# A change to a kernel

A Trainium2 kernel in Tile for eight cores. Each change is traced through the code before it is run; then its result is given, and at the end why.

## The inputs

From the reference program:

~~~python
kernel_name = 'mk_seq_postln_d1_jaxref_r4_80ed1f'
_drawn_inputs = setup_float32
def setup_float32(seed: int=0):
    np.random.seed(seed)
    _w = jnp.asarray
    def _L0_attn_setup():
        import jax, jax.numpy as jnp
        import numpy as np
        N_HEADS = 16
        WINDOW = 128
        EPS = 1e-06
        NEG_INF = -1e+30
        def _l2norm(t):
            n = jnp.sqrt(jnp.sum(t * t, axis=-1, keepdims=True))
            return t / jnp.maximum(n, EPS)
        key = jax.random.key(0)
        ks = jax.random.split(key, 5)
        B, T, D = (2, 512, 256)
        scale = 1.0 / np.sqrt(D)
        return {'x': jax.random.normal(ks[0], (B, T, D), dtype=jnp.float32), 'Wq': jax.random.normal(ks[1], (D, D), dtype=jnp.float32) * scale, 'Wk': jax.random.normal(ks[2], (D, D), dtype=jnp.float32) * scale, 'Wv': jax.random.normal(ks[3], (D, D), dtype=jnp.float32) * scale, 'Wo': jax.random.normal(ks[4], (D, D), dtype=jnp.float32) * scale}
    _L0_attn_in = _L0_attn_setup()
    def _L0_ffn_setup():
        import jax, jax.numpy as jnp
        import numpy as np
        def _binarize(w):
            alpha = jax.lax.stop_gradient(jnp.mean(jnp.abs(w), axis=1, keepdims=True))
            bw = alpha * jnp.sign(w)
            return w + jax.lax.stop_gradient(bw - w)
        key = jax.random.key(0)
        k1, k2, k3, k4, k5 = jax.random.split(key, 5)
        D, H = (256, 1024)
        x = jax.random.normal(k1, (64, 196, D), dtype=jnp.float32)
        w1 = jax.random.normal(k2, (H, D), dtype=jnp.float32) * 0.02
        b1 = jax.random.normal(k3, (H,), dtype=jnp.float32) * 0.02
        w2 = jax.random.normal(k4, (D, H), dtype=jnp.float32) * 0.02
        b2 = jax.random.normal(k5, (D,), dtype=jnp.float32) * 0.02
        return {'x': x, 'w1': w1, 'b1': b1, 'w2': w2, 'b2': b2}
    _L0_ffn_in = _L0_ffn_setup()
    _d = {'L0_attn_x': _L0_attn_in['x'], 'L0_attn_Wq': _L0_attn_in['Wq'], 'L0_attn_Wk': _L0_attn_in['Wk'], 'L0_attn_Wv': _L0_attn_in['Wv'], 'L0_attn_Wo': _L0_attn_in['Wo'], 'L0_ffn_w1': _L0_ffn_in['w1'], 'L0_ffn_b1': _L0_ffn_in['b1'], 'L0_ffn_w2': _L0_ffn_in['w2'], 'L0_ffn_b2': _L0_ffn_in['b2']}
    _x0 = _d['L0_attn_x']
    _d['L0_attn_x'] = jax.random.normal(jax.random.fold_in(jax.random.key(0), 1), (1, 4096, 256), dtype=_x0.dtype)
    del _x0
    return _d
def setup_float32(seed=0):
    import zlib
    import numpy as np
    out = dict(_drawn_inputs(seed))
    spreads = {}
    factors = {'L0_ffn_b1': 8.0, 'L0_ffn_b2': 2.923}
    for name, (base, spread) in spreads.items():
        noise = np.random.default_rng([zlib.crc32(name.encode()), seed]).standard_normal(out[name].shape)
        drawn = base * np.exp(spread * noise) if base else spread * noise
        out[name] = jnp.asarray(drawn.astype(out[name].dtype))
    for name, factor in factors.items():
        out[name] = (out[name] * factor).astype(out[name].dtype)
    return out
def setup_inputs():
    return {k: jnp.asarray(v).astype(jnp.bfloat16) for k, v in setup_float32(0).items()}
~~~

## The kernel

This version passes the check below.

~~~python
import numpy as np
import ml_dtypes
import concourse.bass as bass
from concourse import mybir
BF = mybir.dt.bfloat16
F32 = mybir.dt.float32
ACT = mybir.ActivationFunctionType
ALU = mybir.AluOpType
AX = mybir.AxisListType
ALL = ("core_a", "core_b", "hbm")
def input_shard_spec():
    return {}
def _consts():
    bf = ml_dtypes.bfloat16
    p = np.arange(128)
    ident = np.eye(128, dtype=np.float32)
    blk = (p[:, None] // 16 == p[None, :] // 16).astype(np.float32)
    on_a = np.zeros((128, 32), np.float32)
    on_a[:, :16] = 1
    on_b = np.zeros((128, 32), np.float32)
    on_b[:, 16:] = 1
    ones = np.ones((128, 128), np.float32)
    c = np.concatenate([ident, blk, on_a, on_b, ones], 1).astype(bf)
    base = np.linspace(0.0, 1.0, 16, dtype=np.float32)
    slopes = np.power(np.float32(2.0), -(np.float32(8.0) * base)).astype(np.float64)
    col = np.arange(256)
    rel = 128 + p[:, None] - col[None, :]
    ok = (rel >= 0) & (rel < 128)
    m = np.exp(-slopes[None, :, None] * np.where(ok, rel, 0)[:, None, :]) * ok[:, None, :]
    lim = np.zeros((128, 2), np.float32)
    lim[:, 0] = np.where(p % 32 < 16, 1e6, 0.0)
    lim[:, 1] = np.where(p % 32 < 16, 0.0, 1e6)
    flag = np.ones((8, 128, 1), np.float32)
    flag[7] = 0
    return c, m.reshape(128, 16 * 256).astype(bf), lim, flag
def kernel(tc, ins, outs):
    nc = tc.nc
    x, out = ins["L0_attn_x"], outs[0]
    cn, mk, lm, fl = _consts()
    cn_d = nc.inline_tensor(cn, "c_pack")
    mk_d = nc.inline_tensor(mk, "c_mask")
    lm_d = nc.inline_tensor(lm, "c_lim")
    fl_d = nc.inline_tensor(fl, "c_flag")
    pid = nc.partition_id()
    xf = x.rearrange("a t d -> (a t) d")
    with (
        tc.sbuf_pool(name="sb", bufs=1) as sb,
        tc.sbuf_pool(name="wk", bufs=3) as wk,
        tc.psum_pool(name="ps", bufs=1) as ps,
    ):
        cpk = sb.tile([128, 448], BF, name="cpk")
        msk = sb.tile([128, 16, 256], BF, name="msk")
        lim = sb.tile([128, 2], F32, name="lim")
        flag = sb.tile([128, 1], F32, name="flag")
        x_sb = sb.tile([128, 5, 256], BF, name="x_sb")
        nc.sync.dma_start(
            out=x_sb[:, 0:4, :], in_=xf[bass.ds(pid * 512, 512), :].rearrange("(b p) d -> p b d", p=128)
        )
        nc.scalar.dma_start(out=cpk[:], in_=cn_d[:, :])
        w_sb = {}
        for nm in ("Wq", "Wk", "Wv", "Wo"):
            w_sb[nm] = sb.tile([128, 2, 256], BF, name="s_" + nm)
        nc.gpsimd.dma_start(out=w_sb["Wq"][:], in_=ins["L0_attn_Wq"].rearrange("(n p) d -> p n d", p=128))
        nc.sync.dma_start(out=x_sb[:, 4, :], in_=xf[bass.ds(((pid + 1) % 8) * 512, 128), :])
        nc.scalar.dma_start(out=w_sb["Wk"][:], in_=ins["L0_attn_Wk"].rearrange("(n p) d -> p n d", p=128))
        nc.gpsimd.dma_start(out=lim[:], in_=lm_d[:, :])
        nc.sync.dma_start(out=w_sb["Wv"][:], in_=ins["L0_attn_Wv"].rearrange("(n p) d -> p n d", p=128))
        nc.sync.dma_start(out=flag[:], in_=fl_d[bass.ds(pid, 1), :, :].rearrange("a p o -> (a p) o"))
        nc.sync.dma_start(out=msk[:], in_=mk_d[:, :].rearrange("p (h c) -> p h c", h=16))
        nc.sync.dma_start(out=w_sb["Wo"][:], in_=ins["L0_attn_Wo"].rearrange("(n p) d -> p n d", p=128))
        w1_sb = sb.tile([128, 8, 256], BF, name="w1_sb")
        w2_sb = sb.tile([128, 2, 1024], BF, name="w2_sb")
        b1_sb = sb.tile([8, 128], BF, name="b1_sb")
        b2_sb = sb.tile([1, 256], BF, name="b2_sb")
        nc.sync.dma_start(out=w1_sb[:], in_=ins["L0_ffn_w1"].rearrange("(n p) d -> p n d", p=128))
        nc.sync.dma_start(out=w2_sb[:], in_=ins["L0_ffn_w2"].rearrange("(n p) h -> p n h", p=128))
        nc.sync.dma_start(out=b1_sb[:], in_=ins["L0_ffn_b1"].rearrange("(n p) -> n p", p=128))
        nc.sync.dma_start(out=b2_sb[:], in_=ins["L0_ffn_b2"].rearrange("(o d) -> o d", o=1))
        ident = cpk[:, 0:128]
        blk = cpk[:, 128:256]
        on_ab = [cpk[:, 256:288], cpk[:, 288:320]]
        ones = cpk[:, 320:448]
        xT = sb.tile([128, 2, 640], BF, name="xT")
        for j in range(2):
            pt = ps.tile([128, 640], BF, tag="t", bufs=2, name="pt", padded_shape=[128, 1024])
            for b in range(5):
                nc.tensor.transpose(pt[:, b * 128 : b * 128 + 128], x_sb[:, b, j * 128 : j * 128 + 128], ident)
            nc.vector.tensor_copy(xT[:, j, :], pt[:])
        wT = {}
        def wtrans(nm, eng):
            t = sb.tile([128, 2, 256], BF, name="t_" + nm)
            pt = ps.tile([128, 2, 256], BF, tag="t", bufs=2, name="ptw", padded_shape=[128, 2, 512])
            for j in range(2):
                for n in range(2):
                    nc.tensor.transpose(
                        pt[:, j, n * 128 : n * 128 + 128], w_sb[nm][:, n, j * 128 : j * 128 + 128], ident
                    )
            if eng == "v":
                nc.vector.tensor_copy(t[:], pt[:])
            else:
                nc.scalar.copy(t[:], pt[:])
            wT[nm] = t
        wtrans("Wq", "s")
        wtrans("Wk", "s")
        wtrans("Wv", "v")
        qh = sb.tile([128, 2, 2, 512], BF, name="qh")
        kh = sb.tile([128, 2, 640], BF, name="kh")
        tiny = sb.tile([128, 1], F32, name="tiny")
        nc.vector.memset(tiny[:], 1e-19)
        for c in range(2):
            for nm, N in (("Wq", 512), ("Wk", 640)):
                pp = ps.tile([128, N], F32, tag="S", bufs=2, name="pp", padded_shape=[128, 1024])
                for lo in range(0, N, 512):
                    hi = min(N, lo + 512)
                    for j in range(2):
                        nc.tensor.matmul(
                            pp[:, lo:hi], wT[nm][:, j, c * 128 : c * 128 + 128], xT[:, j, lo:hi],
                            start=(j == 0), stop=(j == 1),
                        )
                sq = wk.tile([128, N], BF, tag="sq", name="sq")
                nc.scalar.activation(sq[:], pp[:], ACT.Square)
                pn = ps.tile([128, N], F32, tag="N", bufs=1, name="pn", padded_shape=[128, 1024])
                for lo in range(0, N, 512):
                    hi = min(N, lo + 512)
                    nc.tensor.matmul(pn[:, lo:hi], blk, sq[:, lo:hi], start=True, stop=True)
                ln = wk.tile([128, N], F32, tag="ln", name="ln")
                nc.scalar.activation(ln[:], pn[:], ACT.Ln, bias=tiny[:])
                r = wk.tile([128, N], F32, tag="r", name="r")
                nc.scalar.activation(r[:], ln[:], ACT.Exp, scale=-0.5)
                if nm == "Wq":
                    for a in range(2):
                        nc.vector.scalar_tensor_tensor(
                            qh[:, c, a, :], r[:], lim[:, a : a + 1], pp[:], op0=ALU.min, op1=ALU.mult
                        )
                else:
                    nc.vector.scalar_tensor_tensor(kh[:, c, :], r[:], 1e6, pp[:], op0=ALU.min, op1=ALU.mult)
        vp = sb.tile([128, 5, 8, 64], BF, name="vp")
        nc.gpsimd.memset(vp[:], 0.0)
        on4 = sb.tile([128, 2, 32], BF, name="on4")
        nc.vector.tensor_scalar(on4[:].rearrange("p a b -> p (a b)"), cpk[:, 256:320], flag[:], None, op0=ALU.mult)
        for b in range(5):
            pv = ps.tile([128, 256], F32, tag="t", bufs=2, name="pv", padded_shape=[128, 512])
            for j in range(2):
                nc.tensor.matmul(
                    pv[:], xT[:, j, b * 128 : b * 128 + 128], wT["Wv"][:, j, :], start=(j == 0), stop=(j == 1)
                )
            pvv = pv[:].rearrange("p (g a d) -> p g a d", a=2, d=16)
            for a in range(2):
                dst = vp[:, b, :, 48 * a : 48 * a + 16]
                if b < 4:
                    nc.vector.tensor_copy(dst, pvv[:, :, a, :])
                else:
                    nc.vector.tensor_scalar(dst, pvv[:, :, a, :], flag[:], None, op0=ALU.mult)
        wtrans("Wo", "v")
        On = sb.tile([128, 2, 512], BF, name="On")
        for c in range(2):
            po = ps.tile([128, 512], F32, tag="N", bufs=1, name="po", padded_shape=[128, 1024])
            pz = ps.tile([128, 512], F32, tag="t", bufs=2, name="pz")
            for half in range(2):
                for kb in (1, 2, 3, 0):
                    pS = ps.tile([128, 2, 2, 256], F32, tag="S", bufs=2, name="pS")
                    for gi in range(2):
                        g = half * 2 + gi
                        rows = slice(32 * g, 32 * g + 32)
                        if kb:
                            parts = [(kb, 0, 256, 128 * (kb - 1))]
                        else:
                            parts = [(0, 128, 256, 0), (4, 0, 128, 384)]
                        for (kk, lo, hi, q0) in parts:
                            nc.tensor.matmul(
                                pS[:, gi, :, lo:hi],
                                kh[rows, c, kk * 128 : kk * 128 + 128],
                                qh[rows, c, :, q0 : q0 + hi - lo],
                                start=True, stop=True,
                            )
                    ex = wk.tile([128, 4, 256], BF, tag="ex", name="ex")
                    nc.scalar.activation(ex[:], pS[:].rearrange("p g a q -> p (g a) q"), ACT.Exp)
                    pT = wk.tile([128, 4, 256], BF, tag="pT", name="pT")
                    h0 = c * 8 + half * 4
                    nc.vector.tensor_tensor(pT[:], ex[:], msk[:, h0 : h0 + 4, :], op=ALU.mult)
                    for gi in range(2):
                        g = half * 2 + gi
                        rows = slice(32 * g, 32 * g + 32)
                        for a in range(2):
                            if kb:
                                parts = [(kb, 0, 256, 128 * (kb - 1))]
                            else:
                                parts = [(0, 128, 256, 0), (4, 0, 128, 384)]
                            for (kk, lo, hi, q0) in parts:
                                st = kb == 1 and a == 0
                                en = kk == 4 and a == 1
                                nc.tensor.matmul(
                                    po[rows, q0 : q0 + hi - lo],
                                    vp[:, kk, c * 4 + g, 32 * a : 32 * a + 32],
                                    pT[:, gi * 2 + a, lo:hi],
                                    start=st, stop=en, skip_group_check=True, tile_position=(0, 32 * g),
                                )
                                nc.tensor.matmul(
                                    pz[rows, q0 : q0 + hi - lo],
                                    on4[:, a, :] if kk == 4 else on_ab[a],
                                    pT[:, gi * 2 + a, lo:hi],
                                    start=st, stop=en, skip_group_check=True, tile_position=(0, 32 * g),
                                )
            rz = wk.tile([128, 512], F32, tag="rz", name="rz")
            nc.vector.reciprocal(rz[:], pz[:])
            nc.vector.tensor_tensor(On[:, c, :], po[:], rz[:], op=ALU.mult)
        al1 = sb.tile([128, 8], F32, name="al1")
        nc.vector.tensor_reduce(al1[:], w1_sb[:], axis=AX.X, op=ALU.add, apply_absolute_value=True)
        nc.vector.tensor_scalar(al1[:], al1[:], 1.0 / 256, None, op0=ALU.mult)
        al2 = sb.tile([128, 2], F32, name="al2")
        nc.vector.tensor_reduce(al2[:], w2_sb[:], axis=AX.X, op=ALU.add, apply_absolute_value=True)
        nc.vector.tensor_scalar(al2[:], al2[:], 1.0 / 1024, None, op0=ALU.mult)
        dg2 = sb.tile([128, 2, 128], BF, name="dg2")
        for n in range(2):
            nc.vector.tensor_scalar(dg2[:, n, :], ident, al2[:, n : n + 1], None, op0=ALU.mult)
        w1T = sb.tile([128, 2, 1024], BF, name="w1T")
        for j in range(2):
            pt = ps.tile([128, 1024], BF, tag="t", bufs=2, name="pw1")
            for n in range(8):
                nc.tensor.transpose(pt[:, n * 128 : n * 128 + 128], w1_sb[:, n, j * 128 : j * 128 + 128], ident)
            nc.scalar.activation(w1T[:, j, :], pt[:], ACT.Sign)
        w2g = sb.tile([128, 2, 1024], BF, name="w2g")
        nc.scalar.activation(w2g[:], w2_sb[:], ACT.Sign)
        w2T = sb.tile([128, 8, 256], BF, name="w2T")
        for n2 in range(4):
            pt = ps.tile([128, 2, 256], F32, tag="t", bufs=2, name="pw2")
            for k in range(2):
                n = n2 * 2 + k
                for j in range(2):
                    nc.tensor.matmul(
                        pt[:, k, j * 128 : j * 128 + 128], w2g[:, j, n * 128 : n * 128 + 128], dg2[:, j, :],
                        start=True, stop=True,
                    )
            nc.vector.tensor_copy(w2T[:, n2 * 2 : n2 * 2 + 2, :], pt[:])
        b1T = sb.tile([128, 8], F32, name="b1T")
        pb = ps.tile([128, 8], BF, tag="t", bufs=2, name="pb", padded_shape=[128, 1024])
        nc.tensor.transpose(pb[:], b1_sb[:], ident[:8, :8])
        nc.vector.tensor_copy(b1T[:], pb[:])
        eps = sb.tile([128, 1], F32, name="eps")
        nc.vector.memset(eps[:], 1e-5)
        def layernorm(py, dst):
            st = wk.tile([128, 6], F32, tag="st", name="st")
            mv = wk.tile([128, 2], F32, tag="mv", name="mv")
            rs = wk.tile([128, 2], F32, tag="rs", name="rs")
            nc.vector.bn_stats(st[:], py)
            nc.vector.bn_aggr(mv[:], st[:])
            nc.scalar.activation(rs[:, 0:1], mv[:, 1:2], ACT.Ln, bias=eps[:])
            nc.scalar.activation(rs[:, 1:2], rs[:, 0:1], ACT.Exp, scale=-0.5)
            nc.vector.tensor_scalar(dst, py, mv[:, 0:1], rs[:, 1:2], op0=ALU.subtract, op1=ALU.mult)
        x1 = sb.tile([128, 4, 256], BF, name="x1")
        x1T = sb.tile([128, 2, 512], BF, name="x1T")
        for b in range(4):
            py = ps.tile([128, 256], F32, tag="t", bufs=2, name="py", padded_shape=[128, 512])
            for c in range(2):
                nc.tensor.matmul(py[:], On[:, c, b * 128 : b * 128 + 128], wT["Wo"][:, c, :], start=(c == 0), stop=False)
            nc.tensor.matmul(py[:], ident, x_sb[:, b, :], start=False, stop=True)
            layernorm(py[:], x1[:, b, :])
            pt = ps.tile([128, 2, 128], BF, tag="N", bufs=1, name="pxt", padded_shape=[128, 2, 1024])
            for j in range(2):
                nc.tensor.transpose(pt[:, j, :], x1[:, b, j * 128 : j * 128 + 128], ident)
            nc.vector.tensor_copy(x1T[:, :, b * 128 : b * 128 + 128], pt[:])
        hT = sb.tile([128, 8, 512], BF, name="hT")
        for n in range(8):
            ph = ps.tile([128, 512], F32, tag="S", bufs=2, name="ph", padded_shape=[128, 1024])
            for j in range(2):
                nc.tensor.matmul(
                    ph[:], w1T[:, j, n * 128 : n * 128 + 128], x1T[:, j, :], start=(j == 0), stop=(j == 1)
                )
            nc.scalar.activation(hT[:, n, :], ph[:], ACT.Gelu, bias=b1T[:, n : n + 1], scale=al1[:, n : n + 1])
        y = sb.tile([128, 4, 256], BF, name="y")
        for b in range(4):
            py = ps.tile([128, 256], F32, tag="t", bufs=2, name="py2", padded_shape=[128, 512])
            nc.tensor.matmul(py[:], ident, x1[:, b, :], start=True, stop=False)
            nc.tensor.matmul(py[:], ones[0:1, :], b2_sb[:], start=False, stop=False)
            for n in range(8):
                nc.tensor.matmul(
                    py[:], hT[:, n, b * 128 : b * 128 + 128], w2T[:, n, :], start=False, stop=(n == 7)
                )
            layernorm(py[:], y[:, b, :])
        every = sb.tile([128, 8, 1024], BF, name="every")
        with tc.collective(replica_groups=[list(range(8))], shared_outs=[every[:]], sems=1) as cc:
            (recv,) = cc.sems
            inc = cc.remote_dma_broadcast_einops(
                every[:], y[:].rearrange("p b d -> p (b d)"), remote_sem=recv, repeat="R p f -> S p R f"
            )
            cc.wait_inc(recv, inc, acquire=[every[:]])
        of = out.rearrange("a t d -> (a t) d").rearrange("(r b p) d -> p r b d", r=8, b=4)
        ev = every[:].rearrange("p r (b d) -> p r b d", b=4)
        for r2 in range(4):
            (nc.sync, nc.scalar)[r2 % 2].dma_start(
                out=of[:, r2 * 2 : r2 * 2 + 2, :, :], in_=ev[:, r2 * 2 : r2 * 2 + 2, :, :]
            )
~~~

## The check

Each version is built for the chip and then run in the instruction-level simulator with its race detector on. The run must end, and the outputs must be finite and agree with the reference within bounds. A version can fail by a data race, a semaphore race, a deadlock, NaN or inf, wrong values, a read of memory that it has not written, or a refusal by the build. The simulator fills memory that was never written with NaN and refuses most reads of bytes that still belong to an earlier tile. Tile gives a tile its slot at its first write; tiles of one tag take their slots in the order in which the code first writes them, while other ready work may be reordered; a deadlock over slots is found when the kernel is built.

## Change 1, to the kernel above

~~~diff
--- before.py
+++ after.py
@@ -4,29 +4,29 @@
 from concourse import mybir
 BF = mybir.dt.bfloat16
 F32 = mybir.dt.float32
+I32 = mybir.dt.int32
 ACT = mybir.ActivationFunctionType
 ALU = mybir.AluOpType
 AX = mybir.AxisListType
 ALL = ("core_a", "core_b", "hbm")
+GROUPS = [list(range(8))]
 def input_shard_spec():
-    return {}
+    return {"L0_ffn_w1": (ALL, None), "L0_ffn_w2": (None, ALL)}
 def _consts():
     bf = ml_dtypes.bfloat16
     p = np.arange(128)
     ident = np.eye(128, dtype=np.float32)
-    blk = (p[:, None] // 16 == p[None, :] // 16).astype(np.float32)
-    on_a = np.zeros((128, 32), np.float32)
-    on_a[:, :16] = 1
-    on_b = np.zeros((128, 32), np.float32)
-    on_b[:, 16:] = 1
-    ones = np.ones((128, 128), np.float32)
-    c = np.concatenate([ident, blk, on_a, on_b, ones], 1).astype(bf)
+    blk = (p[:, None] // 16 == np.arange(8)[None, :]).astype(np.float32)
+    ones = np.ones((128, 384), np.float32)
+    c = np.concatenate([ident, blk, ones], 1).astype(bf)
     base = np.linspace(0.0, 1.0, 16, dtype=np.float32)
     slopes = np.power(np.float32(2.0), -(np.float32(8.0) * base)).astype(np.float64)
-    col = np.arange(256)
-    rel = 128 + p[:, None] - col[None, :]
-    ok = (rel >= 0) & (rel < 128)
-    m = np.exp(-slopes[None, :, None] * np.where(ok, rel, 0)[:, None, :]) * ok[:, None, :]
+    col = np.arange(128)
+    m = np.zeros((128, 16, 2, 128))
+    for i in range(2):
+        rel = 128 * i + p[:, None] - col[None, :]
+        ok = (rel >= 0) & (rel < 128)
+        m[:, :, i, :] = np.exp(-slopes[None, :, None] * np.where(ok, rel, 0)[:, None, :]) * ok[:, None, :]
     lim = np.zeros((128, 2), np.float32)
     lim[:, 0] = np.where(p % 32 < 16, 1e6, 0.0)
     lim[:, 1] = np.where(p % 32 < 16, 0.0, 1e6)
@@ -41,51 +41,59 @@
     mk_d = nc.inline_tensor(mk, "c_mask")
     lm_d = nc.inline_tensor(lm, "c_lim")
     fl_d = nc.inline_tensor(fl, "c_flag")
-    pid = nc.partition_id()
+    pid = nc.sync.partition_id()
     xf = x.rearrange("a t d -> (a t) d")
     with (
         tc.sbuf_pool(name="sb", bufs=1) as sb,
         tc.sbuf_pool(name="wk", bufs=3) as wk,
         tc.psum_pool(name="ps", bufs=1) as ps,
     ):
-        cpk = sb.tile([128, 448], BF, name="cpk")
+        nc.scalar.preload_act_table_set("natural_log_exp_and_others")
+        cpk = sb.tile([128, 520], BF, name="cpk")
         msk = sb.tile([128, 16, 256], BF, name="msk")
         lim = sb.tile([128, 2], F32, name="lim")
         flag = sb.tile([128, 1], F32, name="flag")
         x_sb = sb.tile([128, 5, 256], BF, name="x_sb")
+        w_sb = {}
+        for nm in ("Wq", "Wk", "Wv", "Wo"):
+            w_sb[nm] = sb.tile([128, 2, 256], BF, name="s_" + nm)
+        w1_sb = sb.tile([128, 256], BF, name="w1_sb")
+        w2_sb = sb.tile([128, 2, 128], BF, name="w2_sb")
+        b1_sb = sb.tile([1, 1024], BF, name="b1_sb")
+        b2_sb = sb.tile([1, 256], BF, name="b2_sb")
+        def wld(eng, nm):
+            eng.dma_start(out=w_sb[nm][:], in_=ins["L0_attn_" + nm].rearrange("(n p) d -> p n d", p=128))
         nc.sync.dma_start(
             out=x_sb[:, 0:4, :], in_=xf[bass.ds(pid * 512, 512), :].rearrange("(b p) d -> p b d", p=128)
         )
+        nc.sync.dma_start(out=x_sb[:, 4, :], in_=xf[bass.ds(((pid + 1) % 8) * 512, 128), :])
         nc.scalar.dma_start(out=cpk[:], in_=cn_d[:, :])
-        w_sb = {}
-        for nm in ("Wq", "Wk", "Wv", "Wo"):
-            w_sb[nm] = sb.tile([128, 2, 256], BF, name="s_" + nm)
-        nc.gpsimd.dma_start(out=w_sb["Wq"][:], in_=ins["L0_attn_Wq"].rearrange("(n p) d -> p n d", p=128))
-        nc.sync.dma_start(out=x_sb[:, 4, :], in_=xf[bass.ds(((pid + 1) % 8) * 512, 128), :])
-        nc.scalar.dma_start(out=w_sb["Wk"][:], in_=ins["L0_attn_Wk"].rearrange("(n p) d -> p n d", p=128))
-        nc.gpsimd.dma_start(out=lim[:], in_=lm_d[:, :])
-        nc.sync.dma_start(out=w_sb["Wv"][:], in_=ins["L0_attn_Wv"].rearrange("(n p) d -> p n d", p=128))
+        wld(nc.gpsimd, "Wq")
+        wld(nc.scalar, "Wk")
+        nc.scalar.dma_start(out=lim[:], in_=lm_d[:, :])
+        wld(nc.sync, "Wv")
         nc.sync.dma_start(out=flag[:], in_=fl_d[bass.ds(pid, 1), :, :].rearrange("a p o -> (a p) o"))
         nc.sync.dma_start(out=msk[:], in_=mk_d[:, :].rearrange("p (h c) -> p h c", h=16))
-        nc.sync.dma_start(out=w_sb["Wo"][:], in_=ins["L0_attn_Wo"].rearrange("(n p) d -> p n d", p=128))
-        w1_sb = sb.tile([128, 8, 256], BF, name="w1_sb")
-        w2_sb = sb.tile([128, 2, 1024], BF, name="w2_sb")
-        b1_sb = sb.tile([8, 128], BF, name="b1_sb")
-        b2_sb = sb.tile([1, 256], BF, name="b2_sb")
-        nc.sync.dma_start(out=w1_sb[:], in_=ins["L0_ffn_w1"].rearrange("(n p) d -> p n d", p=128))
+        nc.sync.dma_start(out=w1_sb[:], in_=ins["L0_ffn_w1"][:, :])
         nc.sync.dma_start(out=w2_sb[:], in_=ins["L0_ffn_w2"].rearrange("(n p) h -> p n h", p=128))
-        nc.sync.dma_start(out=b1_sb[:], in_=ins["L0_ffn_b1"].rearrange("(n p) -> n p", p=128))
+        wld(nc.sync, "Wo")
+        nc.sync.dma_start(out=b1_sb[:], in_=ins["L0_ffn_b1"].rearrange("(o n) -> o n", o=1))
         nc.sync.dma_start(out=b2_sb[:], in_=ins["L0_ffn_b2"].rearrange("(o d) -> o d", o=1))
         ident = cpk[:, 0:128]
-        blk = cpk[:, 128:256]
-        on_ab = [cpk[:, 256:288], cpk[:, 288:320]]
-        ones = cpk[:, 320:448]
+        blk = cpk[:, 128:136]
+        ones = cpk[:, 136:520]
+        tiny = sb.tile([128, 1], F32, name="tiny")
+        nc.vector.memset(tiny[:], 1e-19)
+        eps = sb.tile([128, 1], F32, name="eps")
+        nc.vector.memset(eps[:], 1e-5)
+        wrm = sb.tile([128, 512], BF, name="wrm")
+        nc.vector.memset(wrm[:], 0.0)
+        v1 = sb.tile([128, 5, 16, 17], BF, name="v1")
+        nc.gpsimd.memset(v1[:, 0:4, :, 16:17], 1.0)
+        pw = ps.tile([128, 512], F32, tag="u", bufs=2, name="pw")
+        for _ in range(7):
+            nc.tensor.matmul(pw[:], wrm[:, 0:128], wrm[:], start=True, stop=True)
         xT = sb.tile([128, 2, 640], BF, name="xT")
-        for j in range(2):
-            pt = ps.tile([128, 640], BF, tag="t", bufs=2, name="pt", padded_shape=[128, 1024])
-            for b in range(5):
-                nc.tensor.transpose(pt[:, b * 128 : b * 128 + 128], x_sb[:, b, j * 128 : j * 128 + 128], ident)
-            nc.vector.tensor_copy(xT[:, j, :], pt[:])
         wT = {}
         def wtrans(nm, eng):
             t = sb.tile([128, 2, 256], BF, name="t_" + nm)
@@ -101,15 +109,19 @@
                 nc.scalar.copy(t[:], pt[:])
             wT[nm] = t
         wtrans("Wq", "s")
+        for j in range(2):
+            pt = ps.tile([128, 640], BF, tag="u", bufs=2, name="pt", padded_shape=[128, 1024])
+            for b in range(5):
+                nc.tensor.transpose(pt[:, b * 128 : b * 128 + 128], x_sb[:, b, j * 128 : j * 128 + 128], ident)
+            nc.vector.tensor_copy(xT[:, j, :], pt[:])
         wtrans("Wk", "s")
-        wtrans("Wv", "v")
         qh = sb.tile([128, 2, 2, 512], BF, name="qh")
         kh = sb.tile([128, 2, 640], BF, name="kh")
-        tiny = sb.tile([128, 1], F32, name="tiny")
-        nc.vector.memset(tiny[:], 1e-19)
         for c in range(2):
-            for nm, N in (("Wq", 512), ("Wk", 640)):
-                pp = ps.tile([128, N], F32, tag="S", bufs=2, name="pp", padded_shape=[128, 1024])
+            pq = ps.tile([128, 512], F32, tag="u", bufs=2, name="pq")
+            pk = ps.tile([128, 640], F32, tag="S", bufs=2, name="pk", padded_shape=[128, 1024])
+            sq = wk.tile([128, 1152], BF, tag="sq", name="sq")
+            for pp, nm, N, o in ((pq, "Wq", 512, 0), (pk, "Wk", 640, 512)):
                 for lo in range(0, N, 512):
                     hi = min(N, lo + 512)
                     for j in range(2):
@@ -117,176 +129,204 @@
                             pp[:, lo:hi], wT[nm][:, j, c * 128 : c * 128 + 128], xT[:, j, lo:hi],
                             start=(j == 0), stop=(j == 1),
                         )
-                sq = wk.tile([128, N], BF, tag="sq", name="sq")
-                nc.scalar.activation(sq[:], pp[:], ACT.Square)
-                pn = ps.tile([128, N], F32, tag="N", bufs=1, name="pn", padded_shape=[128, 1024])
-                for lo in range(0, N, 512):
-                    hi = min(N, lo + 512)
-                    nc.tensor.matmul(pn[:, lo:hi], blk, sq[:, lo:hi], start=True, stop=True)
-                ln = wk.tile([128, N], F32, tag="ln", name="ln")
-                nc.scalar.activation(ln[:], pn[:], ACT.Ln, bias=tiny[:])
-                r = wk.tile([128, N], F32, tag="r", name="r")
-                nc.scalar.activation(r[:], ln[:], ACT.Exp, scale=-0.5)
-                if nm == "Wq":
-                    for a in range(2):
-                        nc.vector.scalar_tensor_tensor(
-                            qh[:, c, a, :], r[:], lim[:, a : a + 1], pp[:], op0=ALU.min, op1=ALU.mult
-                        )
-                else:
-                    nc.vector.scalar_tensor_tensor(kh[:, c, :], r[:], 1e6, pp[:], op0=ALU.min, op1=ALU.mult)
-        vp = sb.tile([128, 5, 8, 64], BF, name="vp")
-        nc.gpsimd.memset(vp[:], 0.0)
-        on4 = sb.tile([128, 2, 32], BF, name="on4")
-        nc.vector.tensor_scalar(on4[:].rearrange("p a b -> p (a b)"), cpk[:, 256:320], flag[:], None, op0=ALU.mult)
+                nc.scalar.activation(sq[:, o : o + N], pp[:], ACT.Square)
+            pn = ps.tile([128, 72], F32, tag="t", bufs=2, name="pn", padded_shape=[128, 512])
+            for b in range(9):
+                nc.tensor.matmul(pn[:, b * 8 : b * 8 + 8], sq[:, b * 128 : b * 128 + 128], blk, start=True, stop=True)
+            ln = wk.tile([128, 72], F32, tag="ln", name="ln")
+            nc.scalar.activation(ln[:], pn[:], ACT.Ln, bias=tiny[:])
+            r = wk.tile([128, 72], BF, tag="r", name="r")
+            nc.scalar.activation(r[:], ln[:], ACT.Exp, scale=-0.5)
+            rq = ps.tile([128, 512], BF, tag="t", bufs=2, name="rq", padded_shape=[128, 1024])
+            rk = ps.tile([128, 640], BF, tag="t", bufs=2, name="rk", padded_shape=[128, 1024])
+            for b in range(9):
+                rr = r[:, b * 8 : b * 8 + 8].unsqueeze(2).to_broadcast([128, 8, 16])
+                dst = rq[:, b * 128 : b * 128 + 128] if b < 4 else rk[:, (b - 4) * 128 : (b - 3) * 128]
+                nc.tensor.transpose(dst, rr, ident)
+            nc.vector.scalar_tensor_tensor(kh[:, c, :], rk[:], 1e6, pk[:], op0=ALU.min, op1=ALU.mult)
+            for a in range(2):
+                nc.vector.scalar_tensor_tensor(
+                    qh[:, c, a, :], rq[:], lim[:, a : a + 1], pq[:], op0=ALU.min, op1=ALU.mult
+                )
+        wtrans("Wv", "s")
         for b in range(5):
             pv = ps.tile([128, 256], F32, tag="t", bufs=2, name="pv", padded_shape=[128, 512])
             for j in range(2):
                 nc.tensor.matmul(
                     pv[:], xT[:, j, b * 128 : b * 128 + 128], wT["Wv"][:, j, :], start=(j == 0), stop=(j == 1)
                 )
-            pvv = pv[:].rearrange("p (g a d) -> p g a d", a=2, d=16)
-            for a in range(2):
-                dst = vp[:, b, :, 48 * a : 48 * a + 16]
-                if b < 4:
-                    nc.vector.tensor_copy(dst, pvv[:, :, a, :])
-                else:
-                    nc.vector.tensor_scalar(dst, pvv[:, :, a, :], flag[:], None, op0=ALU.mult)
+            pvv = pv[:].rearrange("p (h d) -> p h d", d=16)
+            if b < 4:
+                nc.scalar.copy(v1[:, b, :, 0:16], pvv)
+            else:
+                nc.scalar.activation(v1[:, b, :, 0:16], pvv, ACT.Copy, scale=flag[:])
+        nc.gpsimd.tensor_scalar(v1[:, 4, :, 16], ones[:, 0:16], flag[:], None, op0=ALU.mult)
         wtrans("Wo", "v")
+        wsend = sb.tile([128, 512], BF, name="wsend")
+        wall = sb.tile([128, 8, 512], BF, name="wall")
+        asend = sb.tile([128, 2], F32, name="asend")
+        aall = sb.tile([128, 8, 2], F32, name="aall")
+        def weight_prep():
+            al1 = sb.tile([128, 1], F32, name="al1")
+            nc.vector.tensor_reduce(al1[:], w1_sb[:], axis=AX.X, op=ALU.add, apply_absolute_value=True)
+            dg1 = sb.tile([128, 128], BF, name="dg1")
+            nc.vector.tensor_scalar(dg1[:], ident, al1[:], 1.0 / 256, op0=ALU.mult, op1=ALU.mult)
+            nc.vector.tensor_reduce(asend[:], w2_sb[:], axis=AX.X, op=ALU.add, apply_absolute_value=True)
+            sg = sb.tile([128, 512], BF, name="sg")
+            nc.scalar.activation(sg[:, 0:256], w1_sb[:], ACT.Sign)
+            nc.scalar.activation(sg[:, 256:512], w2_sb[:].rearrange("p n h -> p (n h)"), ACT.Sign)
+            pt = ps.tile([128, 256], F32, tag="t", bufs=2, name="pw1", padded_shape=[128, 512])
+            for j in range(2):
+                nc.tensor.matmul(
+                    pt[:, j * 128 : j * 128 + 128], sg[:, j * 128 : j * 128 + 128], dg1[:], start=True, stop=True
+                )
+            nc.vector.tensor_copy(wsend[:, 0:256], pt[:])
+            pt2 = ps.tile([128, 256], BF, tag="t", bufs=2, name="pw2", padded_shape=[128, 1024])
+            for j in range(2):
+                nc.tensor.transpose(pt2[:, j * 128 : j * 128 + 128], sg[:, 256 + j * 128 : 384 + j * 128], ident)
+            nc.vector.tensor_copy(wsend[:, 256:512], pt2[:])
+            with tc.collective(replica_groups=GROUPS, shared_outs=[wall[:], aall[:]], sems=1) as cc:
+                (recv,) = cc.sems
+                inc = cc.remote_dma_broadcast_einops(wall[:], wsend[:], remote_sem=recv, repeat="R p f -> S p R f")
+                inc += cc.remote_dma_broadcast_einops(aall[:], asend[:], remote_sem=recv, repeat="R p f -> S p R f")
+                cc.wait_inc(recv, inc, acquire=[wall[:], aall[:]])
+        alb = sb.tile([128, 256], BF, name="alb")
+        w2s = sb.tile([128, 8, 256], BF, name="w2s")
+        def weight_recv():
+            al2 = sb.tile([128, 2], F32, name="al2")
+            nc.vector.tensor_reduce(al2[:], aall[:].rearrange("p r j -> p j r"), axis=AX.X, op=ALU.add)
+            dg2 = sb.tile([128, 2, 128], BF, name="dg2")
+            pa = ps.tile([128, 256], F32, tag="t", bufs=2, name="pa", padded_shape=[128, 512])
+            for j in range(2):
+                nc.vector.tensor_scalar(
+                    dg2[:, j, :], ident, al2[:, j : j + 1], 1.0 / 1024, op0=ALU.mult, op1=ALU.mult
+                )
+                nc.tensor.matmul(pa[:, j * 128 : j * 128 + 128], ones[:, 0:128], dg2[:, j, :], start=True, stop=True)
+            nc.vector.tensor_copy(alb[:], pa[:])
+            nc.gpsimd.tensor_tensor(
+                w2s[:], wall[:, :, 256:512], alb[:].unsqueeze(1).to_broadcast([128, 8, 256]), op=ALU.mult
+            )
         On = sb.tile([128, 2, 512], BF, name="On")
-        for c in range(2):
-            po = ps.tile([128, 512], F32, tag="N", bufs=1, name="po", padded_shape=[128, 1024])
-            pz = ps.tile([128, 512], F32, tag="t", bufs=2, name="pz")
-            for half in range(2):
-                for kb in (1, 2, 3, 0):
-                    pS = ps.tile([128, 2, 2, 256], F32, tag="S", bufs=2, name="pS")
+        x1 = sb.tile([128, 4, 256], BF, name="x1")
+        x1T = sb.tile([128, 2, 512], BF, name="x1T")
+        for qb in range(4):
+            po = ps.tile([128, 16, 17], F32, tag="u", bufs=2, name="po", padded_shape=[128, 16, 32])
+            for t in range(4):
+                c = t // 2
+                pS = ps.tile([128, 2, 2, 2, 128], F32, tag="S", bufs=2, name="pS")
+                for i in range(2):
                     for gi in range(2):
-                        g = half * 2 + gi
+                        g = (t % 2) * 2 + gi
                         rows = slice(32 * g, 32 * g + 32)
-                        if kb:
-                            parts = [(kb, 0, 256, 128 * (kb - 1))]
-                        else:
-                            parts = [(0, 128, 256, 0), (4, 0, 128, 384)]
-                        for (kk, lo, hi, q0) in parts:
-                            nc.tensor.matmul(
-                                pS[:, gi, :, lo:hi],
-                                kh[rows, c, kk * 128 : kk * 128 + 128],
-                                qh[rows, c, :, q0 : q0 + hi - lo],
-                                start=True, stop=True,
-                            )
-                    ex = wk.tile([128, 4, 256], BF, tag="ex", name="ex")
-                    nc.scalar.activation(ex[:], pS[:].rearrange("p g a q -> p (g a) q"), ACT.Exp)
-                    pT = wk.tile([128, 4, 256], BF, tag="pT", name="pT")
-                    h0 = c * 8 + half * 4
-                    nc.vector.tensor_tensor(pT[:], ex[:], msk[:, h0 : h0 + 4, :], op=ALU.mult)
-                    for gi in range(2):
-                        g = half * 2 + gi
-                        rows = slice(32 * g, 32 * g + 32)
-                        for a in range(2):
-                            if kb:
-                                parts = [(kb, 0, 256, 128 * (kb - 1))]
-                            else:
-                                parts = [(0, 128, 256, 0), (4, 0, 128, 384)]
-                            for (kk, lo, hi, q0) in parts:
-                                st = kb == 1 and a == 0
-                                en = kk == 4 and a == 1
-                                nc.tensor.matmul(
-                                    po[rows, q0 : q0 + hi - lo],
-                                    vp[:, kk, c * 4 + g, 32 * a : 32 * a + 32],
-                                    pT[:, gi * 2 + a, lo:hi],
-                                    start=st, stop=en, skip_group_check=True, tile_position=(0, 32 * g),
-                                )
-                                nc.tensor.matmul(
-                                    pz[rows, q0 : q0 + hi - lo],
-                                    on4[:, a, :] if kk == 4 else on_ab[a],
-                                    pT[:, gi * 2 + a, lo:hi],
-                                    start=st, stop=en, skip_group_check=True, tile_position=(0, 32 * g),
-                                )
-            rz = wk.tile([128, 512], F32, tag="rz", name="rz")
-            nc.vector.reciprocal(rz[:], pz[:])
-            nc.vector.tensor_tensor(On[:, c, :], po[:], rz[:], op=ALU.mult)
-        al1 = sb.tile([128, 8], F32, name="al1")
-        nc.vector.tensor_reduce(al1[:], w1_sb[:], axis=AX.X, op=ALU.add, apply_absolute_value=True)
-        nc.vector.tensor_scalar(al1[:], al1[:], 1.0 / 256, None, op0=ALU.mult)
-        al2 = sb.tile([128, 2], F32, name="al2")
-        nc.vector.tensor_reduce(al2[:], w2_sb[:], axis=AX.X, op=ALU.add, apply_absolute_value=True)
-        nc.vector.tensor_scalar(al2[:], al2[:], 1.0 / 1024, None, op0=ALU.mult)
-        dg2 = sb.tile([128, 2, 128], BF, name="dg2")
-        for n in range(2):
-            nc.vector.tensor_scalar(dg2[:, n, :], ident, al2[:, n : n + 1], None, op0=ALU.mult)
-        w1T = sb.tile([128, 2, 1024], BF, name="w1T")
-        for j in range(2):
-            pt = ps.tile([128, 1024], BF, tag="t", bufs=2, name="pw1")
-            for n in range(8):
-                nc.tensor.transpose(pt[:, n * 128 : n * 128 + 128], w1_sb[:, n, j * 128 : j * 128 + 128], ident)
-            nc.scalar.activation(w1T[:, j, :], pt[:], ACT.Sign)
-        w2g = sb.tile([128, 2, 1024], BF, name="w2g")
-        nc.scalar.activation(w2g[:], w2_sb[:], ACT.Sign)
-        w2T = sb.tile([128, 8, 256], BF, name="w2T")
-        for n2 in range(4):
-            pt = ps.tile([128, 2, 256], F32, tag="t", bufs=2, name="pw2")
-            for k in range(2):
-                n = n2 * 2 + k
-                for j in range(2):
-                    nc.tensor.matmul(
-                        pt[:, k, j * 128 : j * 128 + 128], w2g[:, j, n * 128 : n * 128 + 128], dg2[:, j, :],
-                        start=True, stop=True,
-                    )
-            nc.vector.tensor_copy(w2T[:, n2 * 2 : n2 * 2 + 2, :], pt[:])
-        b1T = sb.tile([128, 8], F32, name="b1T")
-        pb = ps.tile([128, 8], BF, tag="t", bufs=2, name="pb", padded_shape=[128, 1024])
-        nc.tensor.transpose(pb[:], b1_sb[:], ident[:8, :8])
-        nc.vector.tensor_copy(b1T[:], pb[:])
-        eps = sb.tile([128, 1], F32, name="eps")
-        nc.vector.memset(eps[:], 1e-5)
-        def layernorm(py, dst):
+                        nc.tensor.matmul(
+                            pS[:, gi, :, i, :],
+                            kh[rows, c, (qb + i) * 128 : (qb + i) * 128 + 128],
+                            qh[rows, c, :, qb * 128 : qb * 128 + 128],
+                            start=True, stop=True,
+                        )
+                ex = wk.tile([128, 1024], BF, tag="ex", name="ex")
+                nc.scalar.activation(ex[:], pS[:].rearrange("p g a i q -> p (g a i q)"), ACT.Exp)
+                pT = wk.tile([128, 4, 2, 128], BF, tag="pT", name="pT")
+                nc.vector.tensor_tensor(
+                    pT[:].rearrange("p h i q -> p (h i q)"), ex[:],
+                    msk[:, t * 4 : t * 4 + 4, :].rearrange("p h c -> p (h c)"), op=ALU.mult,
+                )
+                for h4 in range(4):
+                    for i in range(2):
+                        nc.tensor.matmul(
+                            po[:, t * 4 + h4, :], pT[:, h4, i, :], v1[:, qb + i, t * 4 + h4, :],
+                            start=(i == 0), stop=(i == 1),
+                        )
+            if qb == 0:
+                weight_prep()
+            if qb == 2:
+                weight_recv()
+            rz = wk.tile([128, 16], F32, tag="rz", name="rz")
+            nc.vector.reciprocal(rz[:], po[:, :, 16])
+            onat = wk.tile([128, 16, 16], BF, tag="on", name="onat")
+            nc.vector.tensor_tensor(
+                onat[:], po[:, :, 0:16], rz[:].unsqueeze(2).to_broadcast([128, 16, 16]), op=ALU.mult
+            )
+            qs = slice(qb * 128, qb * 128 + 128)
+            pt = ps.tile([128, 2, 128], BF, tag="t", bufs=2, name="pot", padded_shape=[128, 2, 512])
+            onf = onat[:].rearrange("p h d -> p (h d)")
+            for j in range(2):
+                nc.tensor.transpose(pt[:, j, :], onf[:, j * 128 : j * 128 + 128], ident)
+            nc.vector.tensor_copy(On[:, :, qs], pt[:])
+            py = ps.tile([128, 256], F32, tag="t", bufs=2, name="py", padded_shape=[128, 512])
+            nc.tensor.matmul(py[:], ident, x_sb[:, qb, :], start=True, stop=False)
+            for c in range(2):
+                nc.tensor.matmul(py[:], On[:, c, qs], wT["Wo"][:, c, :], start=False, stop=(c == 1))
             st = wk.tile([128, 6], F32, tag="st", name="st")
             mv = wk.tile([128, 2], F32, tag="mv", name="mv")
             rs = wk.tile([128, 2], F32, tag="rs", name="rs")
-            nc.vector.bn_stats(st[:], py)
+            nc.vector.bn_stats(st[:], py[:])
             nc.vector.bn_aggr(mv[:], st[:])
             nc.scalar.activation(rs[:, 0:1], mv[:, 1:2], ACT.Ln, bias=eps[:])
             nc.scalar.activation(rs[:, 1:2], rs[:, 0:1], ACT.Exp, scale=-0.5)
-            nc.vector.tensor_scalar(dst, py, mv[:, 0:1], rs[:, 1:2], op0=ALU.subtract, op1=ALU.mult)
-        x1 = sb.tile([128, 4, 256], BF, name="x1")
-        x1T = sb.tile([128, 2, 512], BF, name="x1T")
-        for b in range(4):
-            py = ps.tile([128, 256], F32, tag="t", bufs=2, name="py", padded_shape=[128, 512])
-            for c in range(2):
-                nc.tensor.matmul(py[:], On[:, c, b * 128 : b * 128 + 128], wT["Wo"][:, c, :], start=(c == 0), stop=False)
-            nc.tensor.matmul(py[:], ident, x_sb[:, b, :], start=False, stop=True)
-            layernorm(py[:], x1[:, b, :])
-            pt = ps.tile([128, 2, 128], BF, tag="N", bufs=1, name="pxt", padded_shape=[128, 2, 1024])
-            for j in range(2):
-                nc.tensor.transpose(pt[:, j, :], x1[:, b, j * 128 : j * 128 + 128], ident)
-            nc.vector.tensor_copy(x1T[:, :, b * 128 : b * 128 + 128], pt[:])
-        hT = sb.tile([128, 8, 512], BF, name="hT")
-        for n in range(8):
-            ph = ps.tile([128, 512], F32, tag="S", bufs=2, name="ph", padded_shape=[128, 1024])
-            for j in range(2):
-                nc.tensor.matmul(
-                    ph[:], w1T[:, j, n * 128 : n * 128 + 128], x1T[:, j, :], start=(j == 0), stop=(j == 1)
-                )
-            nc.scalar.activation(hT[:, n, :], ph[:], ACT.Gelu, bias=b1T[:, n : n + 1], scale=al1[:, n : n + 1])
-        y = sb.tile([128, 4, 256], BF, name="y")
-        for b in range(4):
-            py = ps.tile([128, 256], F32, tag="t", bufs=2, name="py2", padded_shape=[128, 512])
-            nc.tensor.matmul(py[:], ident, x1[:, b, :], start=True, stop=False)
-            nc.tensor.matmul(py[:], ones[0:1, :], b2_sb[:], start=False, stop=False)
-            for n in range(8):
-                nc.tensor.matmul(
-                    py[:], hT[:, n, b * 128 : b * 128 + 128], w2T[:, n, :], start=False, stop=(n == 7)
-                )
-            layernorm(py[:], y[:, b, :])
-        every = sb.tile([128, 8, 1024], BF, name="every")
-        with tc.collective(replica_groups=[list(range(8))], shared_outs=[every[:]], sems=1) as cc:
-            (recv,) = cc.sems
-            inc = cc.remote_dma_broadcast_einops(
-                every[:], y[:].rearrange("p b d -> p (b d)"), remote_sem=recv, repeat="R p f -> S p R f"
-            )
-            cc.wait_inc(recv, inc, acquire=[every[:]])
+            nc.vector.tensor_scalar(x1[:, qb, :], py[:], mv[:, 0:1], rs[:, 1:2], op0=ALU.subtract, op1=ALU.mult)
+            pt = ps.tile([128, 2, 128], BF, tag="t", bufs=2, name="pxt", padded_shape=[128, 2, 512])
+            for j in range(2):
+                nc.tensor.transpose(pt[:, j, :], x1[:, qb, j * 128 : j * 128 + 128], ident)
+            nc.vector.tensor_copy(x1T[:, :, qs], pt[:])
+        nc.scalar.preload_act_table_set("gelu_and_others")
         of = out.rearrange("a t d -> (a t) d").rearrange("(r b p) d -> p r b d", r=8, b=4)
-        ev = every[:].rearrange("p r (b d) -> p r b d", b=4)
-        for r2 in range(4):
-            (nc.sync, nc.scalar)[r2 % 2].dma_start(
-                out=of[:, r2 * 2 : r2 * 2 + 2, :, :], in_=ev[:, r2 * 2 : r2 * 2 + 2, :, :]
-            )
+        for gi, (b0, nb) in enumerate(((0, 3), (3, 1))):
+            N = nb * 128
+            t0 = b0 * 128
+            per = 1024 // (512 if nb > 1 else 128)
+            hT = sb.tile([128, 8, N], BF, name=f"hT{gi}")
+            for n0 in range(0, 8, per):
+                ph = ps.tile(
+                    [128, per, N], F32, tag="S", bufs=2, name="ph", padded_shape=[128, per, 1024 // per]
+                )
+                for n in range(n0, n0 + per):
+                    for j in range(2):
+                        nc.tensor.matmul(
+                            ph[:, n - n0, :], wall[:, n, j * 128 : j * 128 + 128], x1T[:, j, t0 : t0 + N],
+                            start=(j == 0), stop=False,
+                        )
+                    nc.tensor.matmul(
+                        ph[:, n - n0, :], b1_sb[:, n * 128 : n * 128 + 128], ones[0:1, 0:N], start=False, stop=True
+                    )
+                nc.scalar.activation(hT[:, n0 : n0 + per, :], ph[:], ACT.Gelu)
+            y = sb.tile([128, nb, 256], BF, name=f"y{gi}")
+            for b in range(nb):
+                py = ps.tile([128, 256], F32, tag="u", bufs=2, name="py2", padded_shape=[128, 512])
+                nc.tensor.matmul(py[:], ident, x1[:, b0 + b, :], start=True, stop=False)
+                nc.tensor.matmul(py[:], ones[0:1, 0:128], b2_sb[:], start=False, stop=False)
+                for n in range(8):
+                    nc.tensor.matmul(
+                        py[:], hT[:, n, b * 128 : b * 128 + 128], w2s[:, n, :], start=False, stop=(n == 7)
+                    )
+                st = wk.tile([128, 6], F32, tag="st", name="st")
+                mv = wk.tile([128, 2], F32, tag="mv", name="mv")
+                nc.vector.bn_stats(st[:], py[:])
+                nc.vector.bn_aggr(mv[:], st[:])
+                ve = wk.tile([128, 1], F32, tag="ve", name="ve")
+                nc.vector.tensor_scalar(ve[:], mv[:, 1:2], 1e-5, None, op0=ALU.add)
+                yi = wk.tile([128, 1], I32, tag="yi", name="yi")
+                nc.vector.tensor_scalar(yi[:], ve[:].bitcast(I32), 1, None, op0=ALU.logical_shift_right)
+                yv = wk.tile([128, 1], I32, tag="yv", name="yv")
+                nc.vector.tensor_scalar(yv[:], yi[:], -1, 1597463007, op0=ALU.mult, op1=ALU.add)
+                yr = yv[:].bitcast(F32)
+                for _ in range(2):
+                    tt = wk.tile([128, 1], F32, tag="tt", name="tt")
+                    nc.vector.scalar_tensor_tensor(tt[:], yr, yr, ve[:], op0=ALU.mult, op1=ALU.mult)
+                    nc.vector.tensor_scalar(tt[:], tt[:], -0.5, 1.5, op0=ALU.mult, op1=ALU.add)
+                    yn = wk.tile([128, 1], F32, tag="yn", name="yn")
+                    nc.vector.tensor_tensor(yn[:], yr, tt[:], op=ALU.mult)
+                    yr = yn[:]
+                nc.vector.tensor_scalar(y[:, b, :], py[:], mv[:, 0:1], yr, op0=ALU.subtract, op1=ALU.mult)
+            every = sb.tile([128, 8, nb * 256], BF, name=f"every{gi}")
+            with tc.collective(replica_groups=GROUPS, shared_outs=[every[:]], sems=1) as cc:
+                (recv,) = cc.sems
+                inc = cc.remote_dma_broadcast_einops(
+                    every[:], y[:].rearrange("p b d -> p (b d)"), remote_sem=recv, repeat="R p f -> S p R f"
+                )
+                cc.wait_inc(recv, inc, acquire=[every[:]])
+            ev = every[:].rearrange("p r (b d) -> p r b d", b=nb)
+            for r2 in range(2):
+                (nc.sync, nc.scalar)[r2].dma_start(
+                    out=of[:, r2 * 4 : r2 * 4 + 4, b0 : b0 + nb, :], in_=ev[:, r2 * 4 : r2 * 4 + 4, :, :]
+                )
~~~

### Trace

1. Hunks in order.
 - Shard spec: w1 arrives as [128,256], w2 as [256,128].
 - `_consts`: `blk` [128,8], `ones` [128,384], mask [128,16,2,128].
 - Loads: `nc.sync.partition_id()`, a table preload, smaller `w1_sb`/`w2_sb`, `b1_sb` as one row.
 - Setup: `tiny`, `eps`, `wrm`, `v1` [128,5,16,17], warm-up `pw` on new PSUM tag "u".
 - Norms: `pq` ("u"), `pk` ("S"), `pn`/`rq`/`rk` ("t"), `r` in BF.
 - V: copies into `v1`, with a flag column on GpSimd.
 - Weights: `weight_prep`, a collective on `wall`/`aall`, `weight_recv`.
 - Attention by `qb`: `pS`, `ex`, `pT`, `po` ("u"), `onat`, `On`, then the first layernorm.
 - FFN: groups of 3 and 1 blocks, integer rsqrt, two output collectives.

2. Shards. 1024/8 = 128 rows of w1 fill `w1_sb` [128,256]. 1024/8 = 128 columns of w2 give "(n p) h -> p n h" = [128,2,128]. Shapes agree. `pid` now lives on sync; its three uses are all `nc.sync.dma_start`. This closes.

3. Constants. 128+8+384 = 520 columns, the width of `cpk`; `ones` is 136:520. Mask: key block qb+i at partition p minus query qb*128+col is 128*i+p-col, the same key-minus-query as the old `128 + p - col`. For i=0 and i=1 it covers the old two halves.

4. PSUM space. "u": `pw` 512 F32 = 2048 B, `po` padded 16*32*4 = 2048 B, `pt` 1024 BF = 2048 B; two slots, 2 banks. "t": every tile 2048 B; 2 banks. "S": 4096 B times two = 4 banks. The total is 8 banks, exactly the capacity. Tag "N" is gone everywhere.

5. Slots in the norm loop, c=0. "t" is taken by `pn`, then `rq`, then `rk`. `rk` needs `pn`'s slot, which is free after the Ln read, and Ln precedes the Exp that the `rk` transposes need. c=1 `pn` takes `rk`'s or `rq`'s slot, whichever is free first, once `kh` or `qh` has been formed. "u": `pw`, `pt`, `pt`, `pq`, `pq`, then `po`; each earlier tile's last read is earlier in the code. No cycle appears.

6. Norm arithmetic. `pn[:, b*8:b*8+8]` = sq-blockᵀ @ blk gives, for each token, eight head sums. Blocks 0..3 are q (columns 0..511 of `sq`), blocks 4..8 are k (512..1151). The transpose input is r broadcast to [128,8,16], so output partition h*16+d holds r for head h. Block 4 goes to `rk[:, 0:128]`, block 8 to `rk[:, 512:640]`. BF in, BF out, 128-element even runs: legal for a transpose.

7. Operands of the instruction that consumes this. `nc.vector.scalar_tensor_tensor(kh[:, c, :], rk[:], 1e6, pk[:], ...)`: where do the two tensors live? `rk` comes from `ps.tile(... tag="t")` and `pk` from `ps.tile(... tag="S")`, so both are in PSUM. The `qh` form takes `rq` (PSUM, "t") and `pq` (PSUM, "u"), with only the pointer scalar `lim` in SBUF. Previously `r` was an SBUF tile from `wk`, leaving one PSUM tensor. The Trainium skill's page "PSUM — Partial Sum Buffer" allows a VectorE instruction at most one tensor input from PSUM; pointer scalars are not counted, and with two the chip reads the second as zeros without an error. `scalar_tensor_tensor` is not in the excepted pairs. No line copies `rk` or `rq` to SBUF first. The rule is broken in six instructions, three per c.

8. Consequence. If the operand rule is checked at build, the kernel is refused. If instead the second input reads as zeros, `kh` and `qh` become 0, every score is 0, Exp gives 1, and attention becomes a mask-weighted mean: finite and wrong. Which of these the check does is not on the printed lines.

9. `v1`. GpSimd memset covers blocks 0..3 column 16; ScalarE writes 0:16 of all five blocks; GpSimd writes `v1[:, 4, :, 16]` from `ones` and `flag`, both SBUF. Every element that the matmuls read has a writer. Core 7 has flag 0, so block 4 adds nothing to numerator or denominator.

10. Attention, t=0: g=0,1, rows 0:32 and 32:64; gi picks separate banks (512 F32 apart), so two row tiles do not share a bank. i=0 and i=1 of one gi use the same row tile. t=2 reuses t=0's slot after its Exp. Last: qb=3, i=1 reads key block 4, columns 512:640, within 640. Head index t*4+gi*2+a equals c*8+2g+a. `po[:, h, :]` accumulates i=0 then i=1 before the next start clears bits, so no open group is lost.

11. `weight_prep`. sgᵀ @ dg1 gives out[d,h] = sign(w1[h,d])*alpha[h]: right. The w2 partial sums in `asend` are summed over 8 ranks as "p r j -> p j r", then scaled by 1/1024. `w2s` on GpSimd reads only SBUF. Both broadcasts add to `recv`, yet the single wait is for their summed `inc`, so a partial count cannot release it. `acquire` names both buffers before `weight_recv` reads them.

12. FFN. Group 0: N=384, per=2, padded [128,2,512], each n in its own bank. Group 1: N=128, per=8, padded [128,8,128] = 4096 B, four complete groups per bank one after another. `ones[0:1, 0:384]` fits. `b1_sb[:, n*128:...]` as stationary with K=1 adds the bias before Gelu; alpha is already in `wall`.

13. Rsqrt. The -1 multiply and the add of 1597463007 run in fp32, rounding by about 128 in a bit pattern; the seed is off by a few percent anyway, and two Newton steps bring it to around 1e-5. The shift by 1 is a raw-bit operation on int32. `tt`, `yn` have three slots and short lives. `py2` is the only PSUM tensor in its final instruction.

14. Outputs. Group 0 writes b 0:3, group 1 writes b 3:4, each with r 0:4 and 4:8: all of `of` once, disjoint. `every0` and `every1` are separate tiles.

15. Weighing. Layout, slots, banks, collectives and head order all hold. The one fault is certain on every schedule: two PSUM tensor inputs in the `kh` and `qh` instructions. A refusal of the operand pair at build would be met first; zeros leading to wrong values come second. A run whose checks ignore the rule would pass, since the rest traces clean. The forecast is a build refusal, with some doubt about whether the rule is enforced.

Verdict before the run: the build refuses it (chance of passing: 36 in 100).

### Result

The version was refused by the build.

~~~text
AssertionError: matmul: the stationary operand (lhsT) lowers to [[72, 128], [1, 8], [0, 16]], which must be a [K, M] pattern with exactly one free dimension (got 3 dims including the partition dim); slice or rearrange lhsT so its free dims merge (the compiler back end: "RHS AP can only have one free dimension")
~~~

## Trying a fix

The refused operand is the first input of `nc.tensor.transpose(dst, rr, ident)`, which the transpose takes as stationary lhsT. `rr` broadcasts eight columns of `r`, whose row is 72: partitions [72, 128], heads [1, 8], repeats [0, 16]. Steps 1 and 0 cannot merge into one free dimension, so slicing alone cannot cure it. Step 6 checked only dtype and run length. The repair can store the sixteen repeats in SBUF; having the Exp write `r` as [128, 72, 16] does so, and each block merges to 128 columns. No other printed stationary operand is a broadcast. Step 7's fault stands behind this one: `rk` with `pk` and `rq` with `pq` give VectorE two PSUM tensors, so both transposed results are copied to SBUF first.

~~~diff
--- before.py
+++ after.py
@@ -136,16 +136,19 @@
             ln = wk.tile([128, 72], F32, tag="ln", name="ln")
             nc.scalar.activation(ln[:], pn[:], ACT.Ln, bias=tiny[:])
-            r = wk.tile([128, 72], BF, tag="r", name="r")
-            nc.scalar.activation(r[:], ln[:], ACT.Exp, scale=-0.5)
+            r = wk.tile([128, 72, 16], BF, tag="r", name="r")
+            nc.scalar.activation(r[:], ln[:].unsqueeze(2).to_broadcast([128, 72, 16]), ACT.Exp, scale=-0.5)
             rq = ps.tile([128, 512], BF, tag="t", bufs=2, name="rq", padded_shape=[128, 1024])
             rk = ps.tile([128, 640], BF, tag="t", bufs=2, name="rk", padded_shape=[128, 1024])
             for b in range(9):
-                rr = r[:, b * 8 : b * 8 + 8].unsqueeze(2).to_broadcast([128, 8, 16])
+                rr = r[:, b * 8 : b * 8 + 8, :].rearrange("p h d -> p (h d)")
                 dst = rq[:, b * 128 : b * 128 + 128] if b < 4 else rk[:, (b - 4) * 128 : (b - 3) * 128]
                 nc.tensor.transpose(dst, rr, ident)
-            nc.vector.scalar_tensor_tensor(kh[:, c, :], rk[:], 1e6, pk[:], op0=ALU.min, op1=ALU.mult)
+            rb = wk.tile([128, 1152], BF, tag="rb", name="rb")
+            nc.scalar.copy(rb[:, 0:512], rq[:])
+            nc.scalar.copy(rb[:, 512:1152], rk[:])
+            nc.vector.scalar_tensor_tensor(kh[:, c, :], rb[:, 512:1152], 1e6, pk[:], op0=ALU.min, op1=ALU.mult)
             for a in range(2):
                 nc.vector.scalar_tensor_tensor(
-                    qh[:, c, a, :], rq[:], lim[:, a : a + 1], pq[:], op0=ALU.min, op1=ALU.mult
+                    qh[:, c, a, :], rb[:, 0:512], lim[:, a : a + 1], pq[:], op0=ALU.min, op1=ALU.mult
                 )
         wtrans("Wv", "s")
~~~

Each block of `r` is now 128 consecutive columns, one free dimension, and the transposed values are the same. `kh` and `qh` keep one PSUM tensor each. The two larger tags cost 3 × 2304 bytes each per partition, well inside SBUF; PSUM tiles are unchanged, and the copies read `rq` and `rk` before `pn` of c=1 needs a slot. The remaining risk is a later line that the build never reached, in the collectives or the integer rsqrt. Chance of passing: 77 in 100.

The patched version was refused by the build.

~~~text
ValueError: Unable to balance aps with more than 3 dims for APs out and every0_843 with shapes [128, 4, 3, 256] and [128, 12, 1, 256]; aps [[256, 128], [131072, 4], [32768, 3], [1, 256]] and [[6144, 128], [256, 12], [1, 1], [1, 256]]
Generated at kernel.py:333
ant_traceback:   File "test.py", line 543, in test_kernel
_ret = kernel(tc, ins, outs)
File "kernel.py", line 333, in kernel
(nc.sync, nc.scalar)[r2].dma_start(
I-849: ACT DMACopy wait:S[DMAHOSTGEN0_88]>=32 wait:S[collective_1_88]>=16 out=[sym_ap(out)] in=[sym_ap(every0_843)] queue=qActDynamicHW mode=Copy oob_is_err=True cce_op=AluOpType.bypass single_packet=False ant_dge_precooked=False  update:S[DMAHW5_88]+=16 layer=timed_kernel
~~~

### A second try, on top of the first

The first fault is gone: the refusal now comes from an output DMA, which the transpose error hid. The message names the scalar queue's store for group 0. Its `out` pattern is [256, 128], [131072, 4], [32768, 3], [1, 256]. A block of 128 rows is 32768 elements and a rank has four, hence 131072. Taking three of four blocks leaves a gap, so ranks and blocks cannot merge and the pattern has four dims; the limit is three. `every0` is dense, so its side merged into twelve. The kernel before the change stored all four blocks, which merge into eight. The slice `b0 : b0 + nb` set it off, on the sync queue's half alike. The repair must give each DMA three dims: one block per DMA does this for both groups and keeps the two queues.

~~~diff
--- before.py
+++ after.py
@@ -331,5 +331,6 @@
             ev = every[:].rearrange("p r (b d) -> p r b d", b=nb)
             for r2 in range(2):
-                (nc.sync, nc.scalar)[r2].dma_start(
-                    out=of[:, r2 * 4 : r2 * 4 + 4, b0 : b0 + nb, :], in_=ev[:, r2 * 4 : r2 * 4 + 4, :, :]
-                )
+                for b in range(nb):
+                    (nc.sync, nc.scalar)[r2].dma_start(
+                        out=of[:, r2 * 4 : r2 * 4 + 4, b0 + b, :], in_=ev[:, r2 * 4 : r2 * 4 + 4, b, :]
+                    )
~~~

Each store is now partitions by four ranks by 256 contiguous elements on both sides, three dims. Six stores for group 0 and two for group 1 write every block of `out` once, without overlap, and each still reads the acquired `every` tile. The message came from the end of the kernel, so most of the build lies behind it. What remains is the run itself: values through the BF `r`, the integer rsqrt, and races around the collectives. Chance of passing: 80 in 100.

The patched version passed the check.

The run confirms that one block per store is accepted and that the patched version passes with the stored repeats; the patched version was not run on a chip. The patch cures both refusals. It gives up the compact `r` and the direct VectorE reads of `rq` and `rk`, adding two ScalarE copies per c, and stores the output with eight DMAs instead of four. The two copies were not tested alone. Storing the repeats is one repair, not one that the rule forces: the 128-column `blk` of the kernel before the change needs no such transpose.

## Why change 1 failed

Two build rules decide the case, both taken from the messages. Outside DoubleRow, a stationary operand, a transpose's input included, must have exactly one free dimension once its free dims merge. A DMA's two sides must balance within three dims.

Before the change, each transpose took a plain slice. The norms needed none: the 128-column `blk` already gave every partition its own head's sum, so `r` was used as it came out. Each store took all four blocks of its ranks, which let ranks and blocks merge.

On a chip. The build refuses this version, so no program exists and nothing reaches a chip.

The trace in hindsight. The forecast of a build refusal was right. Its cause was wrong: step 7's PSUM pair was expected, and the message names a stationary operand, the transpose's `rr`. Step 6 is false where it says "legal for a transpose": it looked at that operand and weighed only dtype and run length. Step 15 is false: "The one fault" leaves out that operand and the output store, and "the rest traces clean" fails on both. Step 14 rightly found the stores complete and disjoint, but did not count their dims.

Step 7's finding stands in the code, three instructions per c and six in all, and the Trainium skill's PSUM page supports it. The patched version lacks it: `rb` lies in SBUF, so `pk` or `pq` is the only PSUM tensor input. The build stopped on another rule, so step 8's doubt whether the pair is refused or computed as zeros stays open (not run).

To carry over. When a change feeds a broadcast or rearranged view to a transpose or as a matmul's lhsT, write out its [step, count] pairs and check that all free dimensions merge into one; a step-0 inner dimension behind a step-1 dimension does not. Count the dims of both sides of a DMA the same way, at most three after merging; a slice that takes only part of a dimension that used to merge can add one.
